# Cross-engine ordering of PSUM bank reads and writes in the token/QKV phase, with reworked waits around the statistics and at phase boundaries

A Trainium2 kernel in raw Bass, reviewed for correctness before it was run.

## The reference

~~~python
import numpy as np
import jax
import jax.numpy as jnp
def _softmax(x, axis=-1):
    return jax.nn.softmax(x, axis=axis)
def _gelu(x):
    return jax.nn.gelu(x, approximate=True)
def _silu(x):
    return jax.nn.silu(x)
def _sigmoid(x):
    return jax.nn.sigmoid(x)
def _layernorm(x, axis=-1, eps=1e-5):
    m = jnp.mean(x, axis=axis, keepdims=True)
    v = jnp.var(x, axis=axis, keepdims=True)
    return (x - m) / jnp.sqrt(v + eps)
def _scatter_add(tgt, idx, src, axis=0):
    return tgt.at[idx].add(src)
def _segment_sum(src, seg, n):
    return jax.ops.segment_sum(src, seg, n)
kernel_name = 'mk_metaformer_d1_conv_nchw384_898b98'
def setup_inputs(seed: int = 0):
    np.random.seed(seed)
    _w = jnp.asarray
    def _rec_inputs():
        import jax
        import jax.numpy as jnp
        _gk = jax.random.key(seed)
        x = -0.0001538 + 1 * jax.random.normal(jax.random.fold_in(_gk, 1), (4, 384, 64, 64), jnp.float32)
        return x
    x = _rec_inputs()
    def _L0_conv_setup():
        import jax, jax.numpy as jnp
        import numpy as np
        DIM = 384
        PD = 96
        QK = 16
        VD = PD
        QKV_OUT = 2 * QK + VD
        EPS = 1e-05
        def _bn(y, g, b, m, v):
            inv = g / jnp.sqrt(v + EPS)
            return y * inv[None, :, None, None] + (b - m * inv)[None, :, None, None]
        key = jax.random.key(seed)
        ks = jax.random.split(key, 12)
        B, H, W = (4, 64, 64)
        x = jax.random.normal(ks[0], (B, DIM, H, W), dtype=jnp.float32)
        ln_w = jnp.ones((PD,), jnp.float32)
        ln_b = jnp.zeros((PD,), jnp.float32)
        w_qkv = jax.random.normal(ks[1], (QKV_OUT, PD), jnp.float32) * 0.05
        bn1_g = jax.random.uniform(ks[2], (QKV_OUT,), jnp.float32, 0.5, 1.5)
        bn1_b = jax.random.normal(ks[3], (QKV_OUT,), jnp.float32) * 0.05
        bn1_m = jax.random.normal(ks[4], (QKV_OUT,), jnp.float32) * 0.05
        bn1_v = jax.random.uniform(ks[5], (QKV_OUT,), jnp.float32, 0.5, 1.5)
        w_proj = jax.random.normal(ks[6], (DIM, DIM), jnp.float32) * 0.02
        bn2_g = jax.random.uniform(ks[7], (DIM,), jnp.float32, 0.5, 1.5)
        bn2_b = jax.random.normal(ks[8], (DIM,), jnp.float32) * 0.05
        bn2_m = jax.random.normal(ks[9], (DIM,), jnp.float32) * 0.05
        bn2_v = jax.random.uniform(ks[10], (DIM,), jnp.float32, 0.5, 1.5)
        return {'x': x, 'ln_w': ln_w, 'ln_b': ln_b, 'w_qkv': w_qkv, 'bn1_g': bn1_g, 'bn1_b': bn1_b, 'bn1_m': bn1_m, 'bn1_v': bn1_v, 'w_proj': w_proj, 'bn2_g': bn2_g, 'bn2_b': bn2_b, 'bn2_m': bn2_m, 'bn2_v': bn2_v}
    _L0_conv_all = _L0_conv_setup()
    _L0_conv_in = {k: v for k, v in _L0_conv_all.items() if k in ('ln_w', 'ln_b', 'w_qkv', 'bn1_g', 'bn1_b', 'bn1_m', 'bn1_v', 'w_proj', 'bn2_g', 'bn2_b', 'bn2_m', 'bn2_v', )}
    del _L0_conv_all
    def _L0_ffn_setup():
        import jax, jax.numpy as jnp
        import numpy as np
        D_MODEL = 384
        D_FF = 1536
        key = jax.random.key(seed)
        k_x, k1, k2, k3, k4 = jax.random.split(key, 5)
        std = 0.02
        return {'x': jax.random.normal(k_x, (16, 2048, D_MODEL), dtype=jnp.float32), 'c_fc_1': std * jax.random.normal(k1, (1536, 32), dtype=jnp.float32), 'c_fc_2': std * jax.random.normal(k2, (1, 12), dtype=jnp.float32), 'c_proj_1': std * jax.random.normal(k3, (32, 1536), dtype=jnp.float32), 'c_proj_2': std * jax.random.normal(k4, (12, 1), dtype=jnp.float32)}
    _L0_ffn_all = _L0_ffn_setup()
    _L0_ffn_in = {k: v for k, v in _L0_ffn_all.items() if k in ('c_fc_1', 'c_fc_2', 'c_proj_1', 'c_proj_2', )}
    del _L0_ffn_all
    return {
        "x": x,
        "L0_conv_ln_w": _L0_conv_in["ln_w"],
        "L0_conv_ln_b": _L0_conv_in["ln_b"],
        "L0_conv_w_qkv": _L0_conv_in["w_qkv"],
        "L0_conv_bn1_g": _L0_conv_in["bn1_g"],
        "L0_conv_bn1_b": _L0_conv_in["bn1_b"],
        "L0_conv_bn1_m": _L0_conv_in["bn1_m"],
        "L0_conv_bn1_v": _L0_conv_in["bn1_v"],
        "L0_conv_w_proj": _L0_conv_in["w_proj"],
        "L0_conv_bn2_g": _L0_conv_in["bn2_g"],
        "L0_conv_bn2_b": _L0_conv_in["bn2_b"],
        "L0_conv_bn2_m": _L0_conv_in["bn2_m"],
        "L0_conv_bn2_v": _L0_conv_in["bn2_v"],
        "L0_ffn_c_fc_1": _L0_ffn_in["c_fc_1"],
        "L0_ffn_c_fc_2": _L0_ffn_in["c_fc_2"],
        "L0_ffn_c_proj_1": _L0_ffn_in["c_proj_1"],
        "L0_ffn_c_proj_2": _L0_ffn_in["c_proj_2"],
    }
def reference(x, L0_conv_ln_w, L0_conv_ln_b, L0_conv_w_qkv, L0_conv_bn1_g, L0_conv_bn1_b, L0_conv_bn1_m, L0_conv_bn1_v, L0_conv_w_proj, L0_conv_bn2_g, L0_conv_bn2_b, L0_conv_bn2_m, L0_conv_bn2_v, L0_ffn_c_fc_1, L0_ffn_c_fc_2, L0_ffn_c_proj_1, L0_ffn_c_proj_2):
    import jax
    import jax.numpy as jnp
    def _L0_conv_ref(x, ln_w, ln_b, w_qkv, bn1_g, bn1_b, bn1_m, bn1_v, w_proj, bn2_g, bn2_b, bn2_m, bn2_v):
        import jax, jax.numpy as jnp
        import numpy as np
        DIM = 384
        PD = 96
        QK = 16
        VD = PD
        QKV_OUT = 2 * QK + VD
        EPS = 1e-05
        def _bn(y, g, b, m, v):
            inv = g / jnp.sqrt(v + EPS)
            return y * inv[None, :, None, None] + (b - m * inv)[None, :, None, None]
        B, C, H, W = x.shape
        N = H * W
        scale = QK ** (-0.5)
        x_attn = x[:, :PD]
        x_skip = x[:, PD:]
        u = x_attn.mean(axis=1, keepdims=True)
        s = ((x_attn - u) ** 2).mean(axis=1, keepdims=True)
        xn = (x_attn - u) / jnp.sqrt(s + EPS)
        xn = xn * ln_w[None, :, None, None] + ln_b[None, :, None, None]
        qkv = jnp.einsum('oc,bchw->bohw', w_qkv, xn)
        qkv = _bn(qkv, bn1_g, bn1_b, bn1_m, bn1_v)
        q = qkv[:, :QK].reshape(B, QK, N)
        k = qkv[:, QK:2 * QK].reshape(B, QK, N)
        v = qkv[:, 2 * QK:].reshape(B, VD, N)
        attn = jax.nn.softmax(jnp.einsum('bcn,bcm->bnm', q, k) * scale, axis=-1)
        out = jnp.einsum('bcn,bmn->bcm', v, attn).reshape(B, VD, H, W)
        xm = jax.nn.relu(jnp.concatenate([out, x_skip], axis=1))
        y = jnp.einsum('oc,bchw->bohw', w_proj, xm)
        y = _bn(y, bn2_g, bn2_b, bn2_m, bn2_v)
        return y
    def _L0_ffn_ref(x, c_fc_1, c_fc_2, c_proj_1, c_proj_2):
        import jax, jax.numpy as jnp
        import numpy as np
        D_MODEL = 384
        D_FF = 1536
        w_fc = jnp.kron(c_fc_1, c_fc_2)
        w_proj = jnp.kron(c_proj_1, c_proj_2)
        h = x @ w_fc.T
        h = jax.nn.gelu(h, approximate=False)
        out = h @ w_proj.T
        return out
    def _gn(v, G=32, eps=1e-5):
        B_, C_, H_, W_ = v.shape
        g = v.reshape(B_, G, C_ // G, H_, W_)
        m = jnp.mean(g, axis=(2, 3, 4), keepdims=True)
        s = jnp.var(g, axis=(2, 3, 4), keepdims=True)
        return ((g - m) / jnp.sqrt(s + eps)).reshape(v.shape)
    def _ln_c(v, eps=1e-6):
        m = jnp.mean(v, axis=1, keepdims=True)
        s = jnp.var(v, axis=1, keepdims=True)
        return (v - m) / jnp.sqrt(s + eps)
    def _ln_t(v, eps=1e-5):
        m = jnp.mean(v, axis=-1, keepdims=True)
        s = jnp.var(v, axis=-1, keepdims=True)
        return (v - m) / jnp.sqrt(s + eps)
    def _to_tokens(v):
        B_, C_, H_, W_ = v.shape
        return v.reshape(B_, C_, H_ * W_).transpose(0, 2, 1)
    def _from_tokens(t, like):
        B_, C_, H_, W_ = like.shape
        return t.transpose(0, 2, 1).reshape(B_, C_, H_, W_)
    x = x + _L0_conv_ref(_ln_c(x), L0_conv_ln_w, L0_conv_ln_b, L0_conv_w_qkv, L0_conv_bn1_g, L0_conv_bn1_b, L0_conv_bn1_m, L0_conv_bn1_v, L0_conv_w_proj, L0_conv_bn2_g, L0_conv_bn2_b, L0_conv_bn2_m, L0_conv_bn2_v)
    t = _to_tokens(x)
    t = t + _L0_ffn_ref(_ln_t(t), L0_ffn_c_fc_1, L0_ffn_c_fc_2, L0_ffn_c_proj_1, L0_ffn_c_proj_2)
    x = _from_tokens(t, x)
    return x
_drawn_inputs = setup_inputs
def setup_inputs(seed=0):
    import zlib
    import numpy as np
    out = dict(_drawn_inputs(seed))
    spreads = {'L0_conv_ln_w': (1.0, 0.6), 'L0_conv_ln_b': (0.0, 0.8)}
    factors = {'L0_conv_w_qkv': 8.0,
     'L0_conv_bn1_g': 8.0,
     'L0_conv_bn1_b': 8.0,
     'L0_conv_bn1_m': 8.0,
     'L0_conv_bn1_v': 8.0,
     'L0_ffn_c_fc_1': 8.0,
     'L0_ffn_c_fc_2': 8.0,
     'L0_ffn_c_proj_1': 8.0,
     'L0_ffn_c_proj_2': 8.0,
     'L0_conv_bn2_b': 4.595,
     'L0_conv_bn2_m': 4.16}
    for name, (base, spread) in spreads.items():
        noise = np.random.default_rng([zlib.crc32(name.encode()), seed]).standard_normal(out[name].shape)
        drawn = base * np.exp(spread * noise) if base else spread * noise
        out[name] = jnp.asarray(drawn.astype(out[name].dtype))
    for name, factor in factors.items():
        out[name] = (out[name] * factor).astype(out[name].dtype)
    return out
~~~

## The kernel before

This version failed with a data race:

~~~text
PsumBankConflict: PSUM bank conflict (core 0): Activation READ(ps) and the earlier DVE READ(ps) both use PSUM bank 0, partitions 0-31, and nothing orders them: the earlier instruction is DVE instruction #98 and engine Activation is only synchronized with DVE instructions through #97. Two engines may not access one 2048-byte PSUM bank within the same 32-partition quadrant at the same time, reads included and whether or not their bytes overlap (here partitions 0-127 on DVE and 0-127 on Activation): the bank is one single-ported RAM per partition and the hardware does not arbitrate. On trn2 the NEFF runs to completion and NRT reports TRAINIUM_NC_ERROR_TYPE_PSUM_COLLISION (NRT_EXEC_COMPLETED_WITH_ERR, code 1004), a colliding read can return corrupted data and a colliding Activation or DVE write is mostly dropped; measured for every pairing of a PE write, an Activation read or write and a DVE read or write in one block, clean across quadrants and across banks. Order the two with a semaphore wait, or put them on different banks. (neuron-cc's scheduler fences such pairs, in a pass concourse does not run; Tile serializes the accesses to each PSUM bank.)
[cut]
~~~

Parts that the change does not touch are left out, as marked.

~~~python
from contextlib import ExitStack
import numpy as np
import concourse.bass as bass
from concourse import mybir
F32, F16, BF16 = mybir.dt.float32, mybir.dt.float16, mybir.dt.bfloat16
ALU = mybir.AluOpType
ACT = mybir.ActivationFunctionType
AX = mybir.AxisListType
ds = bass.ds
B, C, H, W = 4, 384, 64, 64
N = H * W
P = 128
PD, QK = 96, 16
QKV = 2 * QK + PD
KT = C // P
CH = 512
NCH = N // CH
TPC = CH // P
NT = N // P
DFF, DR, DB = 1536, 32, 12
JT = DFF // P
SK = C - PD
NSTK = 6 * QK
NROW = NSTK + 3
VP = 2 * PD + 2
VN = 2 * PD + 1
KPU = 2
NU = NT // KPU
UW = KPU * CH
RING = 4
LN_IN_EPS, LN_ATTN_EPS, LN_FFN_EPS, BN_EPS = 1e-6, 1e-5, 1e-5, 1e-5
F16_TOP = 2.0 ** 14
SKIP_SCALE = 2.0 ** 9
U_SCALE = 2.0 ** 9
W_TOP = 2.0 ** 12
TINY = 1e-30
LOG_TOP = float(np.log(F16_TOP))
SCALE = QK ** -0.5
POOL_LOW = (0, 1, 3, 4, 6, 7, 9, 10, 12)
DVE_HIGH = (13, 15)
DVE_LOW = tuple(i for i in range(NU) if i not in POOL_LOW)
ACT_HIGH = tuple(i for i in range(NU) if i not in DVE_HIGH)
MAX_AT = [3, 2, 3, 2, 3, 2, 3, 2, 3, 2, 3, 2, 2, 0, 0, 0]
MAX_ROWS_AT = 13
NMX = TPC * NCH
N_LOADS = 20
MXC = NMX + 2
def build(nc, A):
    ctx = ExitStack()
    with ctx:
        def sb(name, shape, dt=F32):
            return ctx.enter_context(nc.sbuf_tensor(name, shape, dt))
        def sem(name):
            return ctx.enter_context(nc.semaphore(name))
# ... lines 55 to 140 left out
        ps = ctx.enter_context(nc.psum_tensor("ps", [P, 8, 512], F32))
        def bank16(b, dt):
            return ps[:, b, :].bitcast(dt)
        w_loaded = sem("w_loaded")
        set_dve = sem("set_dve")
        set_pe = sem("set_pe")
        set_pool = sem("set_pool")
        bn_var_ready = sem("bn_var_ready")
        norm_ready = sem("norm_ready")
        w1_ready = sem("w1_ready")
        tau_ready = sem("tau_ready")
        wp_ready = sem("wp_ready")
        set_up = sem("set_up")
        x_loaded = [sem("x_loaded0"), sem("x_loaded1")]
        x_free = sem("x_free")
        tok_ready = sem("tok_ready")
        a_banks_free = sem("a_banks_free")
        a_stat = sem("a_stat")
        a_var = sem("a_var")
        a_rstd = sem("a_rstd")
        a_skip = sem("a_skip")
        a_parts = sem("a_parts")
        a_qkv = sem("a_qkv")
        stk_ready = sem("stk_ready")
        stk_turned = sem("stk_turned")
        skip_f = sem("skip_f")
        skip_hi = sem("skip_hi")
        skip_lo = sem("skip_lo")
        v_hi = sem("v_hi")
        v_lo = sem("v_lo")
        st_ready = sem("st_ready")
        exp_done = sem("exp_done")
        high_act = sem("high_act")
        high_dve = sem("high_dve")
        low_dve = sem("low_dve")
        low_pool = sem("low_pool")
        pv_done = sem("pv_done")
        mx_ready = sem("mx_ready")
        mx_free = sem("mx_free")
        nm_step = sem("nm_step")
        acs_ready = sem("acs_ready")
        post = sem("post")
        xt_ready = sem("xt_ready")
        xt_copied = sem("xt_copied")
        y_ready = sem("y_ready")
        y_scaled = sem("y_scaled")
        x1_ready = sem("x1_ready")
        u_ready = sem("u_ready")
        u_taken = sem("u_taken")
        c_stat = sem("c_stat")
        c_var = sem("c_var")
        c_rstd = sem("c_rstd")
        u_split = sem("u_split")
        ut_ready = sem("ut_ready")
        ut_copied = sem("ut_copied")
        h_ready = sem("h_ready")
        g_ready = sem("g_ready")
        z_ready = sem("z_ready")
        z_copied = sem("z_copied")
        ff_ready = sem("ff_ready")
        out_ready = sem("out_ready")
        stored = [sem("stored0"), sem("stored1")]
        x_v = A["x"].rearrange("b (k p) h w -> p b k (h w)", p=P)
        out_v = A["out"].rearrange("b (k p) h w -> p b k (h w)", p=P)
        block = ctx.enter_context(nc.Block())
        @block.sync
        def _(sp):
            def col(v):
                return v.rearrange("(p o) -> p o", o=1)
            loads = [
                (ident[:, :], A["ident"]), (rep[:, :], A["rep"]),
                (blk[:, :, :], A["blk"].rearrange("(k p) a -> p k a", p=P)), (blkt[:, :], A["blkt"]),
                (raw_qkv[:, :], A["w_qkv"]),
                (lnw[:, :], A["ln_w"].partition_broadcast(P)), (lnb[:, :], A["ln_b"].partition_broadcast(P)),
                (bn1[:, 0:1], col(A["bn1_g"])), (bn1[:, 1:2], col(A["bn1_b"])),
                (bn1[:, 2:3], col(A["bn1_m"])), (bn1[:, 3:4], col(A["bn1_v"])),
                (bn2[:, 0, :], A["bn2_g"].rearrange("(k p) -> p k", p=P)),
                (bn2[:, 1, :], A["bn2_b"].rearrange("(k p) -> p k", p=P)),
                (bn2[:, 2, :], A["bn2_m"].rearrange("(k p) -> p k", p=P)),
                (bn2[:, 3, :], A["bn2_v"].rearrange("(k p) -> p k", p=P)),
                (raw_p, A["w_proj"].rearrange("(k p) c -> p k c", p=P)),
                (raw_f, A["c_fc_1"].rearrange("(j p) a -> p j a", p=P)),
                (raw_p1, A["c_proj_1"]),
# ... lines 224 to 249 left out
            for s in range(2):
                sp.wait_ge(stored[s], 16 * B * NCH // 2)
        @block.tensor
        def _(pe):
            mm = pe.matmul
            pe.wait_ge(w1_ready, 1)
            pe.transpose(ps[0:PD, 0, 0:P], w1, ident[:, :])
            mm(ps[:, 1, 0:P], ones[:, :], diag[:, :], start=True, stop=True).then_inc(set_pe, 1)
            pe.wait_ge(tau_ready, 1)
            mm(ps[:, 2, 0:PD], ones[:, :], diag[:, 2 * QK:], start=True, stop=True).then_inc(set_pe, 1)
            mm(ps[:, 3, 0:1], ones[0:DB, :], fccol[:, 0:1], start=True, stop=True)
            mm(ps[:, 3, 1:2], ones[0:DB, :], fccol[:, 2:3], start=True, stop=True)
            for k in range(KT):
                mm(ps[:, 3, 2 + k:3 + k], rep[:, k * P:(k + 1) * P], fccol[:, 0:1], start=True, stop=True)
            mm(ps[:, 4, 0:C], p2b[:, :], rep[:, :], start=True, stop=True).then_inc(set_pe, 1)
            for j in range(JT):
                last = pe.transpose(ps[:, 5, j * DR:(j + 1) * DR], raw_p1[:, j * P:(j + 1) * P], ident[0:DR, 0:DR])
            last.then_inc(set_pe, 1)
            pe.wait_ge(wp_ready, 1)
            for k in range(KT):
                for part, src in ((0, wph0), (1, wpl0)):
                    for o in range(KT):
                        last = pe.transpose(bank16((6, 7, 0)[k], F16)[:, part * 512 + o * P:part * 512 + (o + 1) * P],
                                            src[:, o, k * P:(k + 1) * P], ident_h[:, :])
            for j in range(JT):
                last = pe.transpose(bank16(1 + j // 8, F16)[0:3 * DR, (j % 8) * P:(j % 8 + 1) * P],
                                    fstk[:, j, :], ident_h[:, :])
            last.then_inc(set_pe, 1)
            pe.wait_ge(set_up, 1)
            def tokens(b, jj, s):
                q = b * NCH + jj * 2 + s
                pe.wait_ge(x_loaded[s], (b * NCH + jj + 1) * 16)
                pe.wait_ge(a_banks_free, q + 1)
                for t in range(TPC):
                    bk = 4 * s + t
                    for k in range(KT):
                        pe.transpose(ps[:, bk, k * P:(k + 1) * P], xin[:, s, k, t * P:(t + 1) * P], ident[:, :])
                    mm(ps[:, bk, C:C + QKV], xin[0:PD, s, 0, t * P:(t + 1) * P], w_qkv[:, :],
                       start=True, stop=True).then_inc(tok_ready, 1)
            def turn_stacks(q, s):
                pe.wait_ge(stk_ready, q + 1)
                for t in range(TPC):
                    bk = bank16(4 * s + t, BF16)
                    pe.transpose(bk[0:NROW, 2 * C:2 * C + P], stk[:, s, t, 0:NROW], ident_b[:, :])
                    last = pe.transpose(bk[0:NSTK, 2 * C + P:2 * C + 2 * P], stk[:, s, t, P:P + NSTK], ident_b[:, :])
                last.then_inc(stk_turned, 1)
            def max_tile(gq, g, idx):
                t, c = divmod(idx, NCH)
                pe.wait_ge(mx_free, gq * MXC + idx + 1)
                mm(ps[:, 4 + idx % 2, :], qs[0:NSTK, ds(g * CH + t * P, P)], ks[0:NSTK, c * CH:(c + 1) * CH],
                   start=True, stop=True).then_inc(mx_ready, 1)
            def max_rows(gq):
                pe.wait_ge(mx_free, gq * MXC + NMX + 1)
                pe.wait_ge(nm_step, (gq + 1) * 5)
                for t in range(TPC):
                    last = pe.transpose(bank16(4, BF16)[0:3, t * P:(t + 1) * P], nms[:, t, :], ident_b[:, :])
                last.then_inc(mx_ready, 1)
            def scores(gq, g, i):
                n = gq * NU + i
                if i == 0:
                    pe.wait_ge(mx_free, (gq + 1) * MXC + 2)
                pe.wait_ge(exp_done, n + 1)
                for h in range(KPU):
                    kt = KPU * i + h
                    last = mm(ps[:, 2 * (i % 2) + h, :], ks[0:NROW, kt * P:(kt + 1) * P], qs[0:NROW, ds(g * CH, CH)],
                              start=True, stop=True)
                last.then_inc(st_ready, 1)
            def values(gq, i):
                if i in POOL_LOW:
                    pe.wait_ge(low_pool, (gq + 1) * len(POOL_LOW) + (POOL_LOW.index(i) + 1))
                else:
                    pe.wait_ge(low_dve, (gq + 1) * len(DVE_LOW) + (DVE_LOW.index(i) + 1))
                if i == 0:
                    pe.wait_ge(acs_ready, gq * 2 + 0)
                for h in range(KPU):
                    kt = KPU * i + h
                    for t in range(TPC):
                        acc = ps[:, 6 + t // 2, (t % 2) * VP:(t % 2) * VP + VN]
                        at = h * CH + t * P
                        mm(acc, p_hi[:, i % RING, at:at + P], vs[:, kt, 0:VN],
                           start=(kt == 0 and t % 2 == 0), stop=False, skip_group_check=True)
                        last = mm(acc[:, 0:PD + 1], p_lo[:, i % RING, at:at + P], vs[:, kt, 0:PD + 1],
                                  start=False, stop=(kt == NT - 1), skip_group_check=True)
# ... lines 333 to 373 left out
                pe.wait_ge(x1_ready, (q + 1) * KT)
                for t in range(TPC):
                    pe.wait_ge(u_taken, q * TPC + t + 1)
                    bk = ps[:, t % 2, :]
                    for k in range(KT):
                        pe.transpose(bk[:, k * P:(k + 1) * P], x1[:, s, k, t * P:(t + 1) * P], ident[:, :])
                    for k in range(KT):
                        last = mm(bk[:, C:C + DR], x1[:, s, k, t * P:(t + 1) * P], fold[:, k, :],
                                  start=(k == 0), stop=(k == KT - 1), skip_group_check=True)
                    last.then_inc(u_ready, 1)
            def ffn(q, s):
                pe.wait_ge(u_split, (q + 1) * 4)
                for t in range(TPC):
                    last = pe.transpose(bank16(3, F16)[0:3 * DR, t * P:(t + 1) * P], us[:, s, t, :], ident_h[:, :])
                last.then_inc(ut_ready, 1)
                pe.wait_ge(ut_copied, q + 1)
                def up(j):
                    pe.wait_ge(g_ready, q * JT + j + 1)
                    mm(ps[:, 6 + j % 2, :], fc1[:, j * P:(j + 1) * P], uc[:, :], start=True, stop=True).then_inc(h_ready, 1)
                def down(r):
                    pe.wait_ge(g_ready, q * JT + 4 * r + 4 + 2)
                    for c in range(4):
                        last = mm(ps[c * DR:(c + 1) * DR, 2, :], p1t[:, 4 * r + c, :], gel[:, 4 * r + c, :],
                                  start=(r == 0), stop=(r == JT // 4 - 1), tile_position=(0, c * DR))
                    if r == JT // 4 - 1:
                        last.then_inc(z_ready, 1)
                for j in range(JT):
                    up(j)
                    if j == 5:
                        down(0)
                    if j == 9:
                        down(1)
                down(2)
            def expand(q):
                pe.wait_ge(z_copied, q + 1)
                for o in range(KT):
                    if o == 2:
                        pe.wait_ge(out_ready, q * KT + 1)
                    mm(ps[:, 4 + o % 2, :], spread[:, o * P:(o + 1) * P], zs[:, :], start=True, stop=True).then_inc(ff_ready, 1)
            with pe.Fori(0, B) as b:
                pe.wait_ge(out_ready, b * (NCH * KT))
                with pe.Fori(0, NCH // 2) as jj:
                    for s in range(2):
                        tokens(b, jj, s)
                        turn_stacks(b * NCH + jj * 2 + s, s)
                gq0 = b * NCH
                pe.wait_ge(a_banks_free, gq0 + NCH + 2)
                pe.wait_ge(v_lo, gq0 + NCH)
                for idx in range(NMX):
                    max_tile(gq0, 0, idx)
                max_rows(gq0)
                scores(gq0, 0, 0)
                scores(gq0, 0, 1)
                with pe.Fori(0, NCH - 1) as g:
                    group(b * NCH + g, g, False)
                group(gq0 + (NCH - 1), NCH - 1, True)
                pe.wait_ge(post, (gq0 + NCH) * 5)
                pe.wait_ge(skip_lo, gq0 + NCH)
                with pe.Fori(0, NCH // 2) as jj:
                    for s in range(2):
                        q = b * NCH + jj * 2 + s
                        turn_input(b, jj * 2 + s, q)
                        project(q)
                        fold_u(q, s)
                        ffn(q, s)
                        expand(q)
        @block.scalar
        def _(act):
            act.sem_inc(exp_done, 2)
            act.sem_inc(a_banks_free, 2)
            act.sem_inc(g_ready, 2)
            def skip_values(b, jj, s):
                q = b * NCH + jj * 2 + s
                act.wait_ge(tok_ready, q * TPC + TPC)
                act.wait_ge(a_skip, (q + 1) * 2)
                act.wait_ge(skip_lo, q)
                for t in range(TPC):
                    last = act.activation(skipf[:, s, t, :], ps[:, 4 * s + t, PD:C], ACT.Relu,
                                          bias=skip_b[:, s, t:t + 1], scale=skip_s[:, s, t:t + 1])
                last.then_inc(skip_f, 1)
                act.wait_ge(skip_f, q + 1)
                act.activation(xm_hi[:, ds((jj * 2 + s) * TPC, TPC), PD:C], skipf[:, s, :, :],
                               ACT.Copy).then_inc(skip_hi, 1)
            def stacks(b, jj, s):
                q = b * NCH + jj * 2 + s
                act.wait_ge(stk_turned, q + 1)
                src = ps[:, 4 * s:4 * s + 4, :].bitcast(BF16)
                at = ds((jj * 2 + s) * CH, CH)
                act.activation(ks[0:NROW, at].rearrange("p (t n) -> p t n", t=TPC),
                               src[0:NROW, :, 2 * C:2 * C + P], ACT.Copy)
                act.activation(qs[0:NSTK, at].rearrange("p (t n) -> p t n", t=TPC),
                               src[0:NSTK, :, 2 * C + P:2 * C + 2 * P], ACT.Copy).then_inc(a_banks_free, 1)
            def exponentials(gq, i):
                n = gq * NU + i
                j = (i - RING) % NU
                if j in POOL_LOW:
                    act.wait_ge(low_pool, (gq + (1 if i >= RING else 0)) * len(POOL_LOW) + (POOL_LOW.index(j) + 1))
                else:
                    act.wait_ge(low_dve, (gq + (1 if i >= RING else 0)) * len(DVE_LOW) + (DVE_LOW.index(j) + 1))
                act.wait_ge(st_ready, n + 1)
                act.activation(p32[:, i % RING, :].rearrange("p (h n) -> p h n", h=KPU),
                               ps[:, 2 * (i % 2):2 * (i % 2) + 2, :], ACT.Exp,
                               bias=log_top[:, 0:1], scale=SCALE).then_inc(exp_done, 1)
            def high(gq, i):
                if i not in ACT_HIGH:
                    return
                n = gq * NU + i
                act.wait_ge(exp_done, n + 3)
                act.wait_ge(pv_done, n + 1)
                act.activation(p_hi[:, i % RING, :], p32[:, i % RING, :], ACT.Copy).then_inc(high_act, 1)
            def take_accumulators(gq):
                act.wait_ge(pv_done, (gq + 1) * NU + RING)
                act.wait_ge(post, gq * 5)
                for h in range(2):
                    act.activation(acs[:, 2 * h:2 * h + 2, 0:VN],
                                   ps[:, 6 + h, 0:2 * VP].rearrange("p (t n) -> p t n", t=2)[:, :, 0:VN],
                                   ACT.Copy).then_inc(acs_ready, 1)
            def group(gq, first, last_group):
                for i in range(NU):
                    if i + 1 < NU:
                        exponentials(gq, i + 1)
                    elif not last_group:
                        exponentials(gq + 1, 0)
                    high(gq, i)
                    if i == 0 and not first:
                        take_accumulators(gq - 1)
            def project_out(q, s):
                for o in range(KT):
                    act.wait_ge(y_ready, q * KT + o + 1)
                    act.wait_ge(x1_ready, q * KT)
                    act.activation(yb[:, o, :], ps[:, 4 + o % 2, :], ACT.Identity,
                                   bias=shift2[:, o:o + 1], scale=wp_unscale[:, o:o + 1]).then_inc(y_scaled, 1)
            def gelus(q):
                act.wait_ge(z_ready, q)
                for j in range(JT):
                    act.wait_ge(h_ready, q * JT + j + 1)
                    act.activation(gel[:, j, :], ps[:, 6 + j % 2, :], ACT.Gelu,
                                   scale=gelu_scale[:, j:j + 1]).then_inc(g_ready, 1)
            act.wait_ge(set_up, 1)
            with act.Fori(0, B) as b:
                with act.Fori(0, NCH // 2) as jj:
                    for s in range(2):
                        skip_values(b, jj, s)
                        stacks(b, jj, s)
                gq0 = b * NCH
                exponentials(gq0, 0)
                group(gq0, True, False)
                with act.Fori(1, NCH - 1) as g:
                    group(b * NCH + g, False, False)
                group(gq0 + (NCH - 1), False, True)
                take_accumulators(gq0 + (NCH - 1))
                with act.Fori(0, NCH // 2) as jj:
                    for s in range(2):
                        q = b * NCH + jj * 2 + s
                        project_out(q, s)
                        gelus(q)
        @block.vector
        def _(v):
            v.sem_inc(x_free, 2)
            v.sem_inc(mx_free, 2)
            v.sem_inc(low_dve, len(DVE_LOW))
            v.sem_inc(pv_done, RING)
            v.sem_inc(u_taken, 2)
            steps = [0]
            def link(ins):
                steps[0] += 1
                ins.then_inc(set_dve, 1)
                v.wait_ge(set_dve, steps[0])
            link(v.memset(ones[:, :], 1.0))
            link(v.memset(expo[:, :], -0.5))
            link(v.memset(half[:, :], 0.5))
            link(v.memset(log_top[:, :], LOG_TOP))
            link(v.memset(stk[:, :, :, :], 1.0))
            link(v.memset(vs[:, :, :], 1.0))
            v.wait_ge(w_loaded, 16 * N_LOADS)
            link(v.tensor_copy(ident_h[:, :], ident[:, :]))
            link(v.tensor_copy(ident_b[:, :], ident[:, :]))
            link(v.tensor_scalar(bvar[:, 0:1], bn1[:, 3:4], BN_EPS, None, ALU.add))
            link(v.tensor_scalar(bvar[:, 1:4], bn2[:, 3, :], BN_EPS, None, ALU.add))
            v.sem_inc(bn_var_ready, 1)
            v.wait_ge(set_pool, 1)
            link(v.tensor_tensor(binv[:, 0:1], binv[:, 0:1], bn1[:, 0:1], ALU.mult))
            link(v.tensor_tensor(binv[:, 1:4], binv[:, 1:4], bn2[:, 0, :], ALU.mult))
            link(v.tensor_tensor(junk, raw_qkv[:, :], lnb[:, :], ALU.mult))
            link(v.tensor_reduce(sc[:, 0:1], junk, AX.X, ALU.add))
            link(v.tensor_tensor(sc[:, 0:1], sc[:, 0:1], bn1[:, 2:3], ALU.subtract))
            link(v.scalar_tensor_tensor(sc[:, 0:1], sc[:, 0:1], binv[:, 0:1], bn1[:, 1:2], ALU.mult, ALU.add))
# ... lines 561 to 566 left out
            link(v.tensor_scalar(sc[:, 2:3], sc[:, 2:3], float(PD), None, ALU.mult))
            v.sem_inc(norm_ready, 1)
            v.wait_ge(set_pool, 2)
            link(v.tensor_reduce(sc[:, 3:4], sc[:, 0:1], AX.X, ALU.max, apply_absolute_value=True))
# ... lines 571 to 576 left out
            link(v.tensor_scalar(diag[:, :], ident[:, :], sc[:, 6:7], None, ALU.mult))
            v.sem_inc(w1_ready, 1)
            v.wait_ge(set_pe, 1)
            link(v.tensor_copy(w_qkv[:, :], ps[0:PD, 0, 0:P]))
# ... lines 581 to 583 left out
            link(v.tensor_scalar(diag[:, :], ident[:, :], sc[:, 3:4], None, ALU.mult))
            v.sem_inc(tau_ready, 1)
            v.wait_ge(set_pe, 2)
            link(v.tensor_copy(colscale[:, 0:PD], ps[:, 2, 0:PD]))
# ... lines 588 to 593 left out
            link(v.reciprocal(wmax[:, :], wp_unscale[:, :]))
            for o in range(KT):
                link(v.tensor_scalar(raw_p[:, o, :], raw_p[:, o, :], wmax[:, o:o + 1], None, ALU.mult))
            link(v.tensor_copy(wph0, raw_p))
            link(v.tensor_tensor(wpl0, raw_p, wph0, ALU.subtract))
            link(v.tensor_tensor(shift2[:, :], bn2[:, 2, :], binv[:, 1:4], ALU.mult))
            link(v.tensor_tensor(shift2[:, :], bn2[:, 1, :], shift2[:, :], ALU.subtract))
            link(v.tensor_reduce(fmax[:, :], raw_f, AX.X, ALU.max, apply_absolute_value=True))
            link(v.tensor_scalar(fmax[:, :], fmax[:, :], TINY, 1.0 / F16_TOP, ALU.max, ALU.mult))
            link(v.reciprocal(fsig[:, :], fmax[:, :]))
            link(v.tensor_tensor(raw_f, raw_f, fsig[:, :].unsqueeze(2).to_broadcast([P, JT, DR]), ALU.mult))
            link(v.tensor_copy(fstk[:, :, 0:DR], raw_f))
            link(v.tensor_copy(fstk[:, :, 2 * DR:3 * DR], raw_f))
            link(v.tensor_tensor(fstk[:, :, DR:2 * DR], raw_f, fstk[:, :, 0:DR], ALU.subtract))
            v.sem_inc(wp_ready, 1)
            v.wait_ge(set_pe, 3)
            link(v.tensor_scalar(sc[:, 7:8], ps[:, 3, 0:1], 1.0 / C, None, ALU.mult))
            link(v.tensor_scalar(sc[:, 8:9], ps[:, 3, 1:2], TINY, 1.0 / U_SCALE, ALU.max, ALU.mult))
            link(v.tensor_copy(sc[:, 10:13], ps[:, 3, 2:5]))
            link(v.reciprocal(sc[:, 9:10], sc[:, 8:9]))
            for k in range(KT):
                link(v.tensor_scalar(fold[:, k, :], blk[:, k, :], sc[:, 10 + k:11 + k], sc[:, 7:8],
                                     ALU.mult, ALU.subtract))
            link(v.tensor_scalar(fold[:, :, :], fold[:, :, :], sc[:, 9:10], None, ALU.mult))
            link(v.tensor_scalar(gelu_scale[:, :], fmax[:, :], sc[:, 8:9], None, ALU.mult))
            link(v.tensor_tensor(spread[:, :], ps[:, 4, 0:C], blkt[:, :], ALU.mult))
            v.wait_ge(set_pe, 4)
            link(v.tensor_copy(p1t[:, :, :], ps[:, 5, 0:JT * DR].rearrange("p (j a) -> p j a", j=JT)))
            v.wait_ge(set_pe, 5)
            for k in range(KT):
                src = bank16((6, 7, 0)[k], F16)
                link(v.tensor_copy(wp_hi[:, k, :], src[:, 0:C]))
                link(v.tensor_copy(wp_lo[:, k, :], src[:, 512:512 + C]))
            link(v.tensor_copy(fc1[:, 0:1024], bank16(1, F16)[0:3 * DR, :]))
            link(v.tensor_copy(fc1[:, 1024:DFF], bank16(2, F16)[0:3 * DR, 0:512]))
            v.sem_inc(set_up, 1)
            def statistics(q, s):
                for t in range(TPC):
                    v.wait_ge(tok_ready, q * TPC + t + 1)
                    v.bn_stats(bst[:, s, t, 0, :], ps[:, 4 * s + t, 0:C])
                    v.bn_stats(bst[:, s, t, 1, :], ps[:, 4 * s + t, 0:PD]).then_inc(a_stat, 1)
                for t in range(TPC):
                    v.wait_ge(a_stat, q * (TPC + 2) + t + 1)
                    v.bn_aggr(mv[:, s, t, 0, :], bst[:, s, t, 0, :])
                    last = v.bn_aggr(mv[:, s, t, 1, :], bst[:, s, t, 1, :])
                last.then_inc(a_stat, 1)
                v.wait_ge(a_stat, q * (TPC + 2) + TPC + 1)
                v.tensor_scalar(var[:, s, 0, :], mv[:, s, :, 0, 1], LN_IN_EPS, None, ALU.add).then_inc(a_stat, 1)
                v.wait_ge(a_stat, q * (TPC + 2) + TPC + 2)
                v.scalar_tensor_tensor(var[:, s, 1, :], var[:, s, 0, :], LN_ATTN_EPS, mv[:, s, :, 1, 1],
                                       ALU.mult, ALU.add).then_inc(a_var, 1)
            def qkv_parts(b, jj, s):
                q = b * NCH + jj * 2 + s
                v.wait_ge(a_rstd, q + 1)
                v.tensor_scalar(skip_s[:, s, :], rstd[:, s, 0, :], SKIP_SCALE, None, ALU.mult).then_inc(a_skip, 1)
                v.wait_ge(a_skip, q * 2 + 1)
                v.scalar_tensor_tensor(skip_b[:, s, :], mv[:, s, :, 0, 0], -1.0, skip_s[:, s, :],
                                       ALU.mult, ALU.mult).then_inc(a_skip, 1)
                v.wait_ge(v_lo, q)
                for t in range(TPC):
                    last = v.scalar_tensor_tensor(qkvf[:, s, t, :], ps[:, 4 * s + t, C:C + QKV], rstd[:, s, 1, t:t + 1],
                                                  bias_qkv[:, :], ALU.mult, ALU.add)
                last.then_inc(a_qkv, 1)
                v.wait_ge(a_qkv, q * 4 + 1)
                v.tensor_copy(parts[:, s, :, 0, :], qkvf[:, s, :, 0:2 * QK]).then_inc(a_qkv, 1)
                v.tensor_copy(vs[:, ds((jj * 2 + s) * TPC, TPC), 0:PD], qkvf[:, s, :, 2 * QK:]).then_inc(v_hi, 1)
                v.wait_ge(a_qkv, q * 4 + 2)
                v.tensor_tensor(rest[:, s, :, :], qkvf[:, s, :, 0:2 * QK], parts[:, s, :, 0, :],
                                ALU.subtract).then_inc(a_qkv, 1)
                v.wait_ge(a_qkv, q * 4 + 3)
                v.tensor_copy(parts[:, s, :, 1, :], rest[:, s, :, :]).then_inc(a_qkv, 1)
                v.wait_ge(a_qkv, q * 4 + 4)
                v.tensor_tensor(parts[:, s, :, 2, :], rest[:, s, :, :], parts[:, s, :, 1, :],
                                ALU.subtract).then_inc(a_parts, 1)
                v.wait_ge(a_parts, q + 1)
                for lo, n in ((0, 3), (3, 2), (5, 1)):
                    v.tensor_copy(stk[:, s, :, lo * QK:(lo + n) * QK].rearrange("p t (l c) -> p t l c", l=n),
                                  parts[:, s, :, 0:n, QK:2 * QK])
                for part, (lo, n) in enumerate(((0, 3), (3, 2), (5, 1))):
                    last = v.tensor_copy(stk[:, s, :, P + lo * QK:P + (lo + n) * QK].rearrange("p t (l c) -> p t l c", l=n),
                                         parts[:, s, :, part:part + 1, 0:QK].to_broadcast([P, TPC, n, QK]))
                last.then_inc(stk_ready, 1)
            def max_tile(gq, idx):
                t, c = divmod(idx, NCH)
# ... lines 678 to 709 left out
                v.tensor_tensor(attn[:, :, :], acs[:, :, 0:PD], acs[:, :, PD + 1:VN], ALU.add).then_inc(post, 1)
                v.wait_ge(post, gq * 5 + 2)
                v.scalar_tensor_tensor(attn[:, :, :], attn[:, :, :], 0.0,
                                       rsum[:, :].unsqueeze(2).to_broadcast([P, TPC, PD]),
                                       ALU.max, ALU.mult).then_inc(post, 1)
                v.wait_ge(post, gq * 5 + 3)
                at = ds(g * TPC, TPC)
                v.tensor_copy(xm_hi[:, at, 0:PD], attn[:, :, :]).then_inc(post, 1)
                v.wait_ge(post, gq * 5 + 4)
                v.tensor_tensor(xm_lo[:, at, 0:PD], attn[:, :, :], xm_hi[:, at, 0:PD], ALU.subtract).then_inc(post, 1)
            def group(gq, g, first, last_group):
                idx = 0
                for i in range(NU):
                    if not last_group:
                        for _ in range(MAX_AT[i]):
                            max_tile(gq + 1, idx)
                            idx += 1
                        if idx == NMX and MAX_AT[i]:
                            max_parts(gq + 1)
                    high_low(gq, i)
                    if i == MAX_ROWS_AT and not last_group:
                        max_rows(gq + 1, g + 1)
                    if i == 3 and not first:
                        finish_group(gq - 1, g - 1)
            def copy_turned(q):
                for k in range(KT):
                    v.wait_ge(xt_ready, q * KT + k + 1)
                    v.tensor_copy(xc[:, k, :, :].rearrange("p a n -> p (a n)"),
                                  bank16(2 + k % 2, F16)).then_inc(xt_copied, 1)
            def residual(b, jj, s, q):
                v.wait_ge(x_loaded[s], (b * NCH + jj + (NCH // 2 + 1)) * 16)
                for o in range(KT):
                    v.wait_ge(y_scaled, q * KT + o + 1)
                    v.tensor_tensor(x1[:, s, o, :], yb[:, o, :], xin[:, s, o, :], ALU.add).then_inc(x1_ready, 1)
                v.wait_ge(x1_ready, (q + 1) * KT)
                v.sem_inc(x_free, 1)
            def folded(q, s):
                for t in range(TPC):
                    v.wait_ge(u_ready, q * TPC + t + 1)
                    v.bn_stats(cst[:, s, t, :], ps[:, t % 2, 0:C]).then_inc(c_stat, 1)
                    v.tensor_copy(uraw[:, s, t, :], ps[:, t % 2, C:C + DR]).then_inc(u_taken, 1)
                for t in range(TPC):
                    v.wait_ge(c_stat, q * (TPC + 1) + t + 1)
                    last = v.bn_aggr(cmv[:, s, t, :], cst[:, s, t, :])
                last.then_inc(c_stat, 1)
                v.wait_ge(c_stat, q * (TPC + 1) + TPC + 1)
                v.tensor_scalar(cvar[:, s, :], cmv[:, s, :, 1], LN_FFN_EPS, None, ALU.add).then_inc(c_var, 1)
            def split_u(q, s):
                v.wait_ge(c_rstd, q + 1)
                v.wait_ge(u_taken, (q + 1) * TPC + 2)
                v.tensor_tensor(uf[:, s, :, :], uraw[:, s, :, :],
                                crstd[:, s, :].unsqueeze(2).to_broadcast([P, TPC, DR]), ALU.mult).then_inc(u_split, 1)
                v.wait_ge(u_split, q * 4 + 1)
                v.tensor_copy(us[:, s, :, 0:DR], uf[:, s, :, :]).then_inc(u_split, 1)
                v.tensor_copy(us[:, s, :, DR:2 * DR], uf[:, s, :, :]).then_inc(u_split, 1)
                v.wait_ge(u_split, q * 4 + 2)
                v.tensor_tensor(us[:, s, :, 2 * DR:3 * DR], uf[:, s, :, :], us[:, s, :, 0:DR],
                                ALU.subtract).then_inc(u_split, 1)
                v.wait_ge(ut_ready, q + 1)
                v.tensor_copy(uc[:, :], bank16(3, F16)[0:3 * DR, 0:CH]).then_inc(ut_copied, 1)
            def results(b, jj, s, q):
                v.wait_ge(z_ready, q + 1)
                v.tensor_copy(zs[:, :], ps[:, 2, :]).then_inc(z_copied, 1)
                v.wait_ge(stored[s], (b * (NCH // 2) + jj) * 16)
                for o in range(KT):
                    v.wait_ge(ff_ready, q * KT + o + 1)
                    v.tensor_tensor(outb[:, s, o, :], ps[:, 4 + o % 2, :], x1[:, s, o, :], ALU.add).then_inc(out_ready, 1)
            with v.Fori(0, B) as b:
                with v.Fori(0, NCH // 2) as jj:
                    for s in range(2):
                        q = b * NCH + jj * 2 + s
                        statistics(q, s)
                        v.sem_inc(x_free, 1)
                        qkv_parts(b, jj, s)
                gq0 = b * NCH
                for idx in range(NMX):
                    max_tile(gq0, idx)
                max_parts(gq0)
                max_rows(gq0, 0)
                group(gq0, 0, True, False)
                with v.Fori(1, NCH - 1) as g:
                    group(b * NCH + g, g, False, False)
                group(gq0 + (NCH - 1), NCH - 1, False, True)
                finish_group(gq0 + (NCH - 1), NCH - 1)
                with v.Fori(0, NCH // 2) as jj:
                    for s in range(2):
# ... lines 796 to 802 left out
        def _(g):
            g.sem_inc(low_pool, len(POOL_LOW))
            g.wait_ge(bn_var_ready, 1)
            g.tensor_tensor(binv[:, :], bvar[:, :], expo[:, 0:4], ALU.pow).then_inc(set_pool, 1)
            g.wait_ge(norm_ready, 1)
            g.tensor_tensor(sc[:, 4:5], sc[:, 2:3], half[:, :], ALU.pow).then_inc(set_pool, 1)
            def chunk_a(b, jj, s):
# ... lines 810 to 818 left out
                g.tensor_tensor(xm_lo[:, tiles, PD:C], skipf[:, s, :, :], xm_hi[:, tiles, PD:C],
                                ALU.subtract).then_inc(skip_lo, 1)
            def low_parts(gq):
                for i in POOL_LOW:
# ... lines 823 to 839 left out
_INS = {"x": "x", "L0_conv_ln_w": "ln_w", "L0_conv_ln_b": "ln_b", "L0_conv_w_qkv": "w_qkv",
# ... lines 841 to 853 left out
def kernel(**inputs):
# ... lines 855 to 862 left out
    for key, a in arrays.items():
        aps[key[3:]] = nc.dram_tensor(key, a.shape, mybir.dt.from_np(a.dtype), kind="ExternalInput").ap()
    aps["out"] = nc.dram_tensor("out_0", (B, C, H, W), F32, kind="ExternalOutput").ap()
# ... lines 866 to 869 left out
~~~

## The change

The kernel is a hand-synchronised block: layer norm, QKV, softmax attention, projection and a factored FFN. Its engines share the eight PSUM banks by semaphore. The change makes ScalarE read the skip columns only after VectorE's last read of the same banks, and makes TensorE write the turned stacks only after ScalarE has read them. It holds the first exponentials of a batch until GpSimd has finished the skip remainders. It also gathers the per-tile statistics waits into one wait, and follows that wait and two phase-boundary waits with an increment of a new semaphore `passed`.

~~~diff
--- before.py
+++ after.py
@@ -178,8 +178,9 @@
         mx_ready = sem("mx_ready")
         mx_free = sem("mx_free")
         nm_step = sem("nm_step")
         acs_ready = sem("acs_ready")
+        passed = sem("passed")
         post = sem("post")
         xt_ready = sem("xt_ready")
         xt_copied = sem("xt_copied")
         y_ready = sem("y_ready")
@@ -287,8 +288,9 @@
                     mm(ps[:, bk, C:C + QKV], xin[0:PD, s, 0, t * P:(t + 1) * P], w_qkv[:, :],
                        start=True, stop=True).then_inc(tok_ready, 1)
             def turn_stacks(q, s):
                 pe.wait_ge(stk_ready, q + 1)
+                pe.wait_ge(skip_f, q + 1)
                 for t in range(TPC):
                     bk = bank16(4 * s + t, BF16)
                     pe.transpose(bk[0:NROW, 2 * C:2 * C + P], stk[:, s, t, 0:NROW], ident_b[:, :])
                     last = pe.transpose(bk[0:NSTK, 2 * C + P:2 * C + 2 * P], stk[:, s, t, P:P + NSTK], ident_b[:, :])
@@ -411,8 +413,9 @@
                         pe.wait_ge(out_ready, q * KT + 1)
                     mm(ps[:, 4 + o % 2, :], spread[:, o * P:(o + 1) * P], zs[:, :], start=True, stop=True).then_inc(ff_ready, 1)
             with pe.Fori(0, B) as b:
                 pe.wait_ge(out_ready, b * (NCH * KT))
+                pe.sem_inc(passed, 1)
                 with pe.Fori(0, NCH // 2) as jj:
                     for s in range(2):
                         tokens(b, jj, s)
                         turn_stacks(b * NCH + jj * 2 + s, s)
@@ -428,8 +431,9 @@
                     group(b * NCH + g, g, False)
                 group(gq0 + (NCH - 1), NCH - 1, True)
                 pe.wait_ge(post, (gq0 + NCH) * 5)
                 pe.wait_ge(skip_lo, gq0 + NCH)
+                pe.sem_inc(passed, 1)
                 with pe.Fori(0, NCH // 2) as jj:
                     for s in range(2):
                         q = b * NCH + jj * 2 + s
                         turn_input(b, jj * 2 + s, q)
@@ -444,9 +448,9 @@
             act.sem_inc(g_ready, 2)
             def skip_values(b, jj, s):
                 q = b * NCH + jj * 2 + s
                 act.wait_ge(tok_ready, q * TPC + TPC)
-                act.wait_ge(a_skip, (q + 1) * 2)
+                act.wait_ge(a_qkv, q * 4 + 1)
                 act.wait_ge(skip_lo, q)
                 for t in range(TPC):
                     last = act.activation(skipf[:, s, t, :], ps[:, 4 * s + t, PD:C], ACT.Relu,
                                           bias=skip_b[:, s, t:t + 1], scale=skip_s[:, s, t:t + 1])
@@ -515,8 +519,9 @@
                     for s in range(2):
                         skip_values(b, jj, s)
                         stacks(b, jj, s)
                 gq0 = b * NCH
+                act.wait_ge(skip_lo, gq0 + NCH)
                 exponentials(gq0, 0)
                 group(gq0, True, False)
                 with act.Fori(1, NCH - 1) as g:
                     group(b * NCH + g, False, False)
@@ -631,10 +636,11 @@
                 for t in range(TPC):
                     v.wait_ge(tok_ready, q * TPC + t + 1)
                     v.bn_stats(bst[:, s, t, 0, :], ps[:, 4 * s + t, 0:C])
                     v.bn_stats(bst[:, s, t, 1, :], ps[:, 4 * s + t, 0:PD]).then_inc(a_stat, 1)
-                for t in range(TPC):
-                    v.wait_ge(a_stat, q * (TPC + 2) + t + 1)
+                v.wait_ge(a_stat, q * (TPC + 2) + TPC)
+                v.sem_inc(passed, 1)
+                for t in range(TPC):
                     v.bn_aggr(mv[:, s, t, 0, :], bst[:, s, t, 0, :])
                     last = v.bn_aggr(mv[:, s, t, 1, :], bst[:, s, t, 1, :])
                 last.then_inc(a_stat, 1)
                 v.wait_ge(a_stat, q * (TPC + 2) + TPC + 1)
@@ -747,10 +753,11 @@
                 for t in range(TPC):
                     v.wait_ge(u_ready, q * TPC + t + 1)
                     v.bn_stats(cst[:, s, t, :], ps[:, t % 2, 0:C]).then_inc(c_stat, 1)
                     v.tensor_copy(uraw[:, s, t, :], ps[:, t % 2, C:C + DR]).then_inc(u_taken, 1)
-                for t in range(TPC):
-                    v.wait_ge(c_stat, q * (TPC + 1) + t + 1)
+                v.wait_ge(c_stat, q * (TPC + 1) + TPC)
+                v.sem_inc(passed, 1)
+                for t in range(TPC):
                     last = v.bn_aggr(cmv[:, s, t, :], cst[:, s, t, :])
                 last.then_inc(c_stat, 1)
                 v.wait_ge(c_stat, q * (TPC + 1) + TPC + 1)
                 v.tensor_scalar(cvar[:, s, :], cmv[:, s, :, 1], LN_FFN_EPS, None, ALU.add).then_inc(c_var, 1)
~~~

## The check

The check is the build for the chip, then a run in the instruction-level simulator with its race detector on. The run must end, and the outputs must be finite and agree with the reference within bounds. The ways it can end:

A. it passes
B. a data race: two accesses to the same memory (SBUF, PSUM or DRAM) that nothing orders, a PSUM bank conflict among them
C. a semaphore race: a wait that different increments can meet, or an increment or clear that is not ordered with a wait and can change what the wait sees
D. deadlock or hang: instructions wait on each other for ever, whether the build finds the cycle, the simulator stops, or the run times out
E. NaN or inf turns up in an output or on the way
F. wrong values: finite, but they differ from the reference by more than the check allows
G. a read of memory that was never written or still holds another tile's data, or an access out of bounds
H. the build refuses the kernel: no space, an operand or instruction that the hardware rules do not allow, or a check of the builder such as low-precision accumulation
I. the chip stops the program with an error

## The review, before the run

**The reported conflict.** VectorE reads bank `4*s+t` in the two `bn_stats` and again in the `qkvf` instruction. ScalarE reads `ps[:, 4 * s + t, PD:C]`. The old wait on `a_skip` covered VectorE only through `skip_b`, so the `qkvf` reads were open. `a_qkv` gets exactly four increments per chunk: last `qkvf`, first `parts`, `rest`, second `parts`. So `act.wait_ge(a_qkv, q * 4 + 1)` is met only once all four `qkvf` reads of chunk q are done. `skip_s` and `skip_b` come earlier in VectorE order, so they are covered too.

**TensorE against ScalarE in the same banks.** `turn_stacks` writes fp32 columns 384 and up of the bank whose columns 96–383 ScalarE reads. Disjoint columns still collide, as the Trainium skill's PSUM page says. `pe.wait_ge(skip_f, q + 1)` closes this, with one `skip_f` increment per chunk. VectorE's reads precede `stk_ready`.

**Bank reuse, chunk q to q+2.** `a_banks_free` starts at 2 and `stacks` adds 1. Chunk q needs q+1, so `stacks(q-2)` has finished. At batch end the wait is `gq0+NCH+2`, which equals every increment so far.

**Cycle check.** ScalarE's skip(q) needs `a_qkv`(q), which needs `a_rstd`(q) and `v_lo` through q-1. TensorE's turn(q) needs skip(q) and `stk_ready`(q). `stk_ready` does not need ScalarE's work on q, and `tokens(q+1)` follows turn(q). No cycle appears. `act.wait_ge(skip_lo, gq0 + NCH)` needs only chunks ScalarE has already fed through `skip_hi`.

**Regrouped waits.** `a_stat` gets 4+1+1 = 6 per chunk, and the waits are 6q+4, 6q+5, 6q+6. `c_stat` gets 4+1 = 5, and the waits are 5q+4 and 5q+5. Both agree on every trip.

**`passed`.** TensorE and VectorE both increment it, but nothing waits on it, so no wait can be met by the wrong increment. Its total is 8 from TensorE and 64 from VectorE.

**Attention phase.**
- Banks 0–3 belong to TensorE and ScalarE. `exp_done` starts at 2, so scores n wait for exponential n-2, and 16 units per group keep the parity.
- Banks 4–5 belong to TensorE and VectorE, with `mx_free` starting at 2 and 34 steps per group. `MAX_AT` sums to 32.
- Banks 6–7 are read by ScalarE after `pv_done`, and the next group's first write waits on `acs_ready`.
- Two accumulators share a bank. Only `t % 2 == 0` at `kt == 0` starts, so the second overwrites on cleared bits, which is sound.

**Projection and FFN phase.**
- Banks 0–1 are guarded by `u_taken`; banks 2–3 by `z_copied` and `ut_copied`.
- Banks 6–7 are guarded by `g_ready`. `down(2)` waits for 12q+14, which is all twelve gelus plus the initial 2.
- Banks 4–5 pass from ScalarE (`yb`) to VectorE (`outb`). Within a chunk, `x1_ready` follows `y_scaled`, so `expand` is safe.
- From chunk to chunk, `project(q+1)` must come after VectorE's `outb` reads of chunk q. That code is not shown.

**Buffers.**
- `skipf`, `qkvf`, `skip_s`, `yb`, `gel`, `uc` and `zs` each have a wait, or a path through TensorE, before reuse.
- The `p32` ring waits on the low parts of unit i-4.
- The new `skip_lo` wait would also cover `p32` if it shares memory with `skipf`. The allocations are not shown.

**Numerics.** These are untouched: split fp16 and bf16 parts, a max row subtracted, and fp32 accumulation.

**Least trust.** The earlier run stopped in the first chunk, so nothing in the shown output confirms the later phases under the detector. The weakest point is the unshown `turn_input`/`project` code where banks 4–5 change hands, together with any shared SBUF views. A further race there is the main alternative.

Chances: A 0.60, B 0.18, C 0.04, D 0.06, E 0.02, F 0.05, G 0.02, H 0.02, I 0.01

Forecast: A

## The result

The version passed the check.

## Why

**The conflict that the earlier run reported.** ScalarE reads `ps[:, 4 * s + t, PD:C]` while VectorE still has to read the same banks for `qkvf`. The earlier version waited on `act.wait_ge(a_skip, (q + 1) * 2)`, which `skip_b` satisfies. The next VectorE instruction in code order that reads PSUM is the first `qkvf` read, with `t = 0`. For `s = 0` that is bank 0, the bank in the message. The message's pair, synchronized through #97 and racing with #98, fits `skip_b` and that read. This is inferred from code order, because some set-up lines are left out and the absolute numbers cannot be counted.

The new line is `act.wait_ge(a_qkv, q * 4 + 1)`. Each chunk raises `a_qkv` four times, and the first of the four is carried by the last `qkvf` read. The value 4q+1 is therefore reached only after all four reads of chunk q. A wait for `q * 4` would already be met by chunk q-1 and would reopen the same conflict (not run).

**TensorE writing back into those banks.** `turn_stacks` writes bf16 columns from `2 * C`, which are fp32 columns 384 and up. VectorE's `qkvf` reads of those columns come before `stk_ready`. ScalarE reads other columns of the same bank, and `pe.wait_ge(skip_f, q + 1)` orders those. Without that line the disjoint columns would not help, since a conflict is judged by bank and quadrant. No run above has only that line missing.

**No cycle.** In TensorE's order, the turn of chunk q stands before the tokens of chunk q+1. The turn waits for ScalarE's skip values of q, whose own waits are on `tok_ready`, `a_qkv` and `skip_lo`; in the printed code none of these needs a later TensorE instruction. A wait of `q + 2` on `skip_f` would hang: that increment needs tokens that TensorE issues after the wait (not run).

**Bank reuse.** `a_banks_free` starts at 2 and rises once per chunk. `pe.wait_ge(a_banks_free, q + 1)` therefore means that `stacks` of chunk q-2, the last user of that half of PSUM inside one batch's token phase, has finished. Across batches other phases use the banks in between, and `pe.wait_ge(out_ready, b * (NCH * KT))` stands before the tokens.

**Regrouped statistics.** `a_stat` rises 4+1+1 = 6 per chunk against waits at 6q+4, 6q+5 and 6q+6. `c_stat` rises 4+1 = 5 against 5q+4 and 5q+5. Each aggregate now waits for all four statistics of its chunk, where before it waited for those up to its own tile.

**`passed`.** It is incremented by TensorE and VectorE, and no printed line waits on it. It cannot release a printed wait early.

**What the evidence does not settle.** Only the pair of versions was run, so the run does not show which of the new lines were needed besides a cure for the reported pair. The reason for `passed` and for the regrouped waits is not shown. `act.wait_ge(skip_lo, gq0 + NCH)` would matter if `p32` shares memory with `skipf`, and the allocations are left out. The hand-over of banks 4–5 in `project` is left out too; only the pass speaks for it.

## On a chip

No chip run is shown. The Trainium skill's PSUM page says a bank collision lets the program run to its end with an error status and possibly wrong data, so the pass is evidence about the semaphore order the detector followed, not about measured silicon. The skill's ScalarE page also reports `exp` errors up to 165 ULP on the chip; numerical agreement there was not run.

## The review in hindsight

The forecast was right. The deciding step was to count `a_qkv` as "exactly four increments per chunk: last `qkvf`, first `parts`, `rest`, second `parts`", which shows that 4q+1 cannot be met by chunk q-1. The second was to treat TensorE's write beside ScalarE's read in the same bank as a conflict in its own right and find `skip_f` closing it. The cycle check, made against TensorE's code order, then found no deadlock brought by the new waits in the printed code.

One statement was given without its ground: "The earlier run stopped in the first chunk". The message gives an instruction number and a bank, not a trip. If the number counts executed instructions, the statement holds: the printed VectorE instructions alone put the `qkvf` reads of chunk 2, the next chunk on bank 0, past #98. The review also showed that `passed` is harmless without saying that its purpose is unknown. The place of least trust, the hand-over of banks 4–5, was left open honestly, and the pass showed no conflict there.

## What to carry to other kernels

When a PSUM conflict is reported between two readers, list every access each engine makes to that bank, and check that the wait covers the other engine's last access before the hand-over as well as the value the consumer needs. Then check the next writer of the bank against every reader, disjoint columns included. For each new wait, count the increments per trip and confirm that the increment it needs does not depend on work that the waiting engine issues later.
